# Class-token path: input load list, store completion semaphores and h1b signalling reworked

A Trainium2 kernel in raw Bass, reviewed for correctness before it was run.

## The reference

~~~python
import numpy as np
import jax
import jax.numpy as jnp
def _softmax(x, axis=-1):
    return jax.nn.softmax(x, axis=axis)
def _gelu(x):
    return jax.nn.gelu(x, approximate=True)
def _silu(x):
    return jax.nn.silu(x)
def _sigmoid(x):
    return jax.nn.sigmoid(x)
def _layernorm(x, axis=-1, eps=1e-05):
    m = jnp.mean(x, axis=axis, keepdims=True)
    v = jnp.var(x, axis=axis, keepdims=True)
    return (x - m) / jnp.sqrt(v + eps)
def _scatter_add(tgt, idx, src, axis=0):
    return tgt.at[idx].add(src)
def _segment_sum(src, seg, n):
    return jax.ops.segment_sum(src, seg, n)
kernel_name = 'mk_vit_tower_cls_d1_tok_img768_r4_eb0aac'
def setup_inputs(seed: int=0):
    np.random.seed(seed)
    _w = jnp.asarray
    def _rec_inputs():
        import jax
        import jax.numpy as jnp
        _rk = jax.random.key(seed)
        x = -0.000596345 + 1.00056 * jax.random.normal(jax.random.fold_in(_rk, 1), (64, 3, 128, 128), jnp.float32)
        cls_tok = 0.02 * jax.random.normal(jax.random.fold_in(_rk, 5), (1, 1, 192), jnp.float32)
        return (x, cls_tok)
    x, cls_tok = _rec_inputs()
    def _L0_tok_setup():
        import jax, jax.numpy as jnp
        import numpy as np
        IMG = 128
        P = 16
        ND = IMG // P
        N = ND * ND
        INF = 3 * P * P
        ATT = 192
        HID = 768
        OUT = 192
        B = 64
        EPS = 1e-05
        def _forward(x, Wq, bq, Wk, bk, Wv, bv, ln_g, ln_b, p1_w, p1_b, w0, b0, w1, b1, w2, b2, w3, b3, w4, b4, p2_w, p2_b):
            b_ = x.shape[0]
            flat = x.reshape(b_, 3, ND, P, ND, P).transpose(0, 2, 4, 1, 3, 5).reshape(b_, N, INF)
            q = jnp.einsum('bnf,nfd->bnd', flat, Wq) + bq
            k = jnp.einsum('bnf,nfd->bnd', flat, Wk) + bk
            v = jnp.einsum('bnf,nfd->bnd', flat, Wv) + bv
            scores = jnp.einsum('bnd,cnd->nbc', q, k) / jnp.sqrt(jnp.float32(ATT))
            attn = jnp.einsum('nbc,cnd->bnd', jax.nn.softmax(scores, axis=-1), v)
            mu = attn.mean(-1, keepdims=True)
            var = ((attn - mu) ** 2).mean(-1, keepdims=True)
            ln = (attn - mu) / jnp.sqrt(var + EPS) * ln_g + ln_b
            att = ln + flat @ p1_w + p1_b
            h = att @ w0 + b0
            h = h @ w1 + b1
            h = h @ w2 + b2
            h = h @ w3 + b3
            h = h @ w4 + b4
            proj = h + att @ p2_w + p2_b
            return jax.nn.softmax(proj, axis=2)
        key = jax.random.key(seed)
        ks = jax.random.split(key, 24)
        w = lambda k, shape: jax.random.normal(k, shape, jnp.float32) * 0.02
        return {'x': jax.random.normal(ks[0], (B, 3, IMG, IMG), jnp.float32), 'Wq': w(ks[1], (N, INF, ATT)), 'bq': w(ks[2], (N, ATT)), 'Wk': w(ks[3], (N, INF, ATT)), 'bk': w(ks[4], (N, ATT)), 'Wv': w(ks[5], (N, INF, ATT)), 'bv': w(ks[6], (N, ATT)), 'ln_g': jnp.ones((ATT,), jnp.float32), 'ln_b': jnp.zeros((ATT,), jnp.float32), 'p1_w': w(ks[7], (INF, ATT)), 'p1_b': w(ks[8], (ATT,)), 'w0': w(ks[9], (ATT, HID)), 'b0': w(ks[10], (HID,)), 'w1': w(ks[11], (HID, HID)), 'b1': w(ks[12], (HID,)), 'w2': w(ks[13], (HID, HID)), 'b2': w(ks[14], (HID,)), 'w3': w(ks[15], (HID, HID)), 'b3': w(ks[16], (HID,)), 'w4': w(ks[17], (HID, OUT)), 'b4': w(ks[18], (OUT,)), 'p2_w': w(ks[19], (ATT, OUT)), 'p2_b': w(ks[20], (OUT,))}
    _L0_tok_all = _L0_tok_setup()
    _L0_tok_in = {k: v for k, v in _L0_tok_all.items() if k in ('Wq', 'bq', 'Wk', 'bk', 'Wv', 'bv', 'ln_g', 'ln_b', 'p1_w', 'p1_b', 'w0', 'b0', 'w1', 'b1', 'w2', 'b2', 'w3', 'b3', 'w4', 'b4', 'p2_w', 'p2_b')}
    del _L0_tok_all
    def _L0_attn_setup():
        import jax, jax.numpy as jnp
        import numpy as np
        D_MODEL = 192
        D_STATE = 16
        BATCH = 2
        SEQLEN = 512
        key = jax.random.key(seed)
        ks = jax.random.split(key, 8)
        s = 0.02
        return {'x': jax.random.normal(ks[0], (BATCH, SEQLEN, D_MODEL), dtype=jnp.float32), 'log_lambda': jax.random.uniform(ks[1], (D_MODEL, D_STATE), dtype=jnp.float32), 'Wd': jax.random.normal(ks[2], (D_MODEL, D_MODEL), dtype=jnp.float32) * s, 'bd': jax.random.normal(ks[3], (D_MODEL,), dtype=jnp.float32) * s, 'WB': jax.random.normal(ks[4], (D_STATE, D_MODEL), dtype=jnp.float32) * s, 'WC': jax.random.normal(ks[5], (D_STATE, D_MODEL), dtype=jnp.float32) * s, 'Wout': jax.random.normal(ks[6], (D_MODEL, D_MODEL * D_STATE), dtype=jnp.float32) * s, 'bout': jax.random.normal(ks[7], (D_MODEL,), dtype=jnp.float32) * s}
    _L0_attn_all = _L0_attn_setup()
    _L0_attn_in = {k: v for k, v in _L0_attn_all.items() if k in ('log_lambda', 'Wd', 'bd', 'WB', 'WC', 'Wout', 'bout')}
    del _L0_attn_all
    def _L0_ffn_setup():
        import jax, jax.numpy as jnp
        import numpy as np
        ACT_SCALE = 0.02
        W_SCALE = 0.01
        EFF_SCALE = ACT_SCALE * W_SCALE
        B, S, D, M = (8, 1024, 192, 192)
        key = jax.random.key(seed)
        kx, kw, kb = jax.random.split(key, 3)
        x = jax.random.normal(kx, (B, S, D), dtype=jnp.float32)
        weight_t = jax.random.randint(kw, (D, M), -128, 128, dtype=jnp.int32).astype(jnp.int8)
        bias = jax.random.normal(kb, (M,), dtype=jnp.float32)
        return {'x': x, 'weight_t': weight_t, 'bias': bias}
    _L0_ffn_all = _L0_ffn_setup()
    _L0_ffn_in = {k: v for k, v in _L0_ffn_all.items() if k in ('weight_t', 'bias')}
    del _L0_ffn_all
    return {'x': x, 'cls_tok': cls_tok, 'L0_tok_Wq': _L0_tok_in['Wq'], 'L0_tok_bq': _L0_tok_in['bq'], 'L0_tok_Wk': _L0_tok_in['Wk'], 'L0_tok_bk': _L0_tok_in['bk'], 'L0_tok_Wv': _L0_tok_in['Wv'], 'L0_tok_bv': _L0_tok_in['bv'], 'L0_tok_ln_g': _L0_tok_in['ln_g'], 'L0_tok_ln_b': _L0_tok_in['ln_b'], 'L0_tok_p1_w': _L0_tok_in['p1_w'], 'L0_tok_p1_b': _L0_tok_in['p1_b'], 'L0_tok_w0': _L0_tok_in['w0'], 'L0_tok_b0': _L0_tok_in['b0'], 'L0_tok_w1': _L0_tok_in['w1'], 'L0_tok_b1': _L0_tok_in['b1'], 'L0_tok_w2': _L0_tok_in['w2'], 'L0_tok_b2': _L0_tok_in['b2'], 'L0_tok_w3': _L0_tok_in['w3'], 'L0_tok_b3': _L0_tok_in['b3'], 'L0_tok_w4': _L0_tok_in['w4'], 'L0_tok_b4': _L0_tok_in['b4'], 'L0_tok_p2_w': _L0_tok_in['p2_w'], 'L0_tok_p2_b': _L0_tok_in['p2_b'], 'L0_attn_log_lambda': _L0_attn_in['log_lambda'], 'L0_attn_Wd': _L0_attn_in['Wd'], 'L0_attn_bd': _L0_attn_in['bd'], 'L0_attn_WB': _L0_attn_in['WB'], 'L0_attn_WC': _L0_attn_in['WC'], 'L0_attn_Wout': _L0_attn_in['Wout'], 'L0_attn_bout': _L0_attn_in['bout'], 'L0_ffn_weight_t': _L0_ffn_in['weight_t'], 'L0_ffn_bias': _L0_ffn_in['bias']}
def reference(x, cls_tok, L0_tok_Wq, L0_tok_bq, L0_tok_Wk, L0_tok_bk, L0_tok_Wv, L0_tok_bv, L0_tok_ln_g, L0_tok_ln_b, L0_tok_p1_w, L0_tok_p1_b, L0_tok_w0, L0_tok_b0, L0_tok_w1, L0_tok_b1, L0_tok_w2, L0_tok_b2, L0_tok_w3, L0_tok_b3, L0_tok_w4, L0_tok_b4, L0_tok_p2_w, L0_tok_p2_b, L0_attn_log_lambda, L0_attn_Wd, L0_attn_bd, L0_attn_WB, L0_attn_WC, L0_attn_Wout, L0_attn_bout, L0_ffn_weight_t, L0_ffn_bias):
    import jax
    import jax.numpy as jnp
    def _L0_tok_ref(x, Wq, bq, Wk, bk, Wv, bv, ln_g, ln_b, p1_w, p1_b, w0, b0, w1, b1, w2, b2, w3, b3, w4, b4, p2_w, p2_b):
        import jax, jax.numpy as jnp
        import numpy as np
        IMG = 128
        P = 16
        ND = IMG // P
        N = ND * ND
        INF = 3 * P * P
        ATT = 192
        HID = 768
        OUT = 192
        B = 64
        EPS = 1e-05
        def _forward(x, Wq, bq, Wk, bk, Wv, bv, ln_g, ln_b, p1_w, p1_b, w0, b0, w1, b1, w2, b2, w3, b3, w4, b4, p2_w, p2_b):
            b_ = x.shape[0]
            flat = x.reshape(b_, 3, ND, P, ND, P).transpose(0, 2, 4, 1, 3, 5).reshape(b_, N, INF)
            q = jnp.einsum('bnf,nfd->bnd', flat, Wq) + bq
            k = jnp.einsum('bnf,nfd->bnd', flat, Wk) + bk
            v = jnp.einsum('bnf,nfd->bnd', flat, Wv) + bv
            scores = jnp.einsum('bnd,cnd->nbc', q, k) / jnp.sqrt(jnp.float32(ATT))
            attn = jnp.einsum('nbc,cnd->bnd', jax.nn.softmax(scores, axis=-1), v)
            mu = attn.mean(-1, keepdims=True)
            var = ((attn - mu) ** 2).mean(-1, keepdims=True)
            ln = (attn - mu) / jnp.sqrt(var + EPS) * ln_g + ln_b
            att = ln + flat @ p1_w + p1_b
            h = att @ w0 + b0
            h = h @ w1 + b1
            h = h @ w2 + b2
            h = h @ w3 + b3
            h = h @ w4 + b4
            proj = h + att @ p2_w + p2_b
            return jax.nn.softmax(proj, axis=2)
        return _forward(x, Wq, bq, Wk, bk, Wv, bv, ln_g, ln_b, p1_w, p1_b, w0, b0, w1, b1, w2, b2, w3, b3, w4, b4, p2_w, p2_b)
    def _L0_attn_ref(x, log_lambda, Wd, bd, WB, WC, Wout, bout):
        import jax, jax.numpy as jnp
        import numpy as np
        D_MODEL = 192
        D_STATE = 16
        BATCH = 2
        SEQLEN = 512
        B, L, D = x.shape
        N = log_lambda.shape[1]
        lam = jax.nn.softplus(log_lambda)
        delta = jax.nn.softplus(jnp.einsum('bld,ed->ble', x, Wd) + bd)
        Bt = jnp.einsum('bld,nd->bln', x, WB)
        Ct = jnp.einsum('bld,nd->bln', x, WC)
        A_d = jnp.exp(-delta[..., None] * lam)
        B_d = delta[..., None] * Bt[:, :, None, :]
        def step(h, inp):
            a, b, c = inp
            h = a * h + b
            y = h * c[:, None, :]
            return (h, y)
        h0 = jnp.zeros((B, D, N), dtype=x.dtype)
        xs = (jnp.swapaxes(A_d, 0, 1), jnp.swapaxes(B_d, 0, 1), jnp.swapaxes(Ct, 0, 1))
        _, ys = jax.lax.scan(step, h0, xs)
        flat = jnp.swapaxes(ys, 0, 1).reshape(B, L, D * N)
        out = jnp.einsum('blk,dk->bld', flat, Wout) + bout
        return out
    def _L0_ffn_ref(x, weight_t, bias):
        import jax, jax.numpy as jnp
        import numpy as np
        ACT_SCALE = 0.02
        W_SCALE = 0.01
        EFF_SCALE = ACT_SCALE * W_SCALE
        B, S, D, M = (8, 1024, 192, 192)
        orig_shape = x.shape
        x_flat = x.reshape(-1, orig_shape[-1])
        x_int8 = jnp.clip(jnp.round(x_flat / ACT_SCALE), -128, 127).astype(jnp.int8)
        acc_i32 = jnp.matmul(x_int8, weight_t, preferred_element_type=jnp.int32)
        out = acc_i32.astype(jnp.float32) * jnp.float32(EFF_SCALE) + bias
        return out.reshape(orig_shape[:-1] + (M,))
    h = _L0_tok_ref(x, L0_tok_Wq, L0_tok_bq, L0_tok_Wk, L0_tok_bk, L0_tok_Wv, L0_tok_bv, L0_tok_ln_g, L0_tok_ln_b, L0_tok_p1_w, L0_tok_p1_b, L0_tok_w0, L0_tok_b0, L0_tok_w1, L0_tok_b1, L0_tok_w2, L0_tok_b2, L0_tok_w3, L0_tok_b3, L0_tok_w4, L0_tok_b4, L0_tok_p2_w, L0_tok_p2_b)
    h = jnp.concatenate([jnp.broadcast_to(cls_tok, (h.shape[0], 1, h.shape[2])), h], axis=1)
    h = h + _L0_attn_ref(_layernorm(h, axis=-1), L0_attn_log_lambda, L0_attn_Wd, L0_attn_bd, L0_attn_WB, L0_attn_WC, L0_attn_Wout, L0_attn_bout)
    h = h + _L0_ffn_ref(_layernorm(h, axis=-1), L0_ffn_weight_t, L0_ffn_bias)
    return h
_drawn_inputs = setup_inputs
def setup_inputs(seed=0):
    import zlib
    import numpy as np
    out = dict(_drawn_inputs(seed))
    spreads = {'L0_tok_ln_g': (1.0, 0.2), 'L0_tok_ln_b': (0.0, 0.1)}
    factors = {'L0_tok_bq': 5.496,
     'L0_tok_bk': 8.0,
     'L0_tok_p1_b': 3.159,
     'L0_tok_b0': 6.351,
     'L0_tok_b1': 4.019,
     'L0_tok_b2': 2.669,
     'L0_attn_bd': 5.963}
    for name, (base, spread) in spreads.items():
        noise = np.random.default_rng([zlib.crc32(name.encode()), seed]).standard_normal(out[name].shape)
        drawn = base * np.exp(spread * noise) if base else spread * noise
        out[name] = jnp.asarray(drawn.astype(out[name].dtype))
    for name, factor in factors.items():
        out[name] = (out[name] * factor).astype(out[name].dtype)
    return out
~~~

## The kernel before

This version passed the check below.

Parts that the change does not touch are left out, as marked.

~~~python
from contextlib import ExitStack
import concourse.bass as bass
from concourse import mybir
ALU = mybir.AluOpType
ACT = mybir.ActivationFunctionType
F32 = mybir.dt.float32
F32R = mybir.dt.float32r
BF16 = mybir.dt.bfloat16
AXX = mybir.AxisListType.X
NB = 64
NPATCH = 64
KT = 6
D = 192
DH = 96
NS = 16
NT = D * NS // 128
QKV = 3 * D
TP = 8
SEG = TP + 1
CH = TP * NB
NPAIR = NPATCH // 2
NCH = NPATCH // TP
EPS = 1e-5
MAGIC = 12582912.0
ATT_SCALE = 1.0 / float(D) ** 0.5
EFF = 0.02 * 0.01
PER_STEP = [[0, 0, 0, 0, 0, 2], [1, 1, 1, 1, 1, 2], [1, 1, 1, 1, 1, 2], [1, 1, 1, 1, 2, 2]]
# ... lines 28 to 36 left out
TILES = tile_plan()
def wait(eng, sem, value):
    if isinstance(value, int) and value <= 0:
        return
    eng.wait_ge(sem, value)
def vit_tower(nc, a, out):
    with ExitStack() as ctx:
        def sb(name, shape, dt=F32):
            return ctx.enter_context(nc.sbuf_tensor(name, shape, dt))
        def psum(name, shape):
            return ctx.enter_context(nc.psum_tensor(name, shape, F32))
        def sem(name):
            return ctx.enter_context(nc.semaphore(name))
        PF = KT * D
        SLOT = 2 * KT * QKV
        wbuf = sb("wbuf", [128, PF + 2 * SLOT])
        xring = sb("xring", [128, 2, KT, 128])
        bv_ring = sb("bv_ring", [128, 2, D])
        bqk = sb("bqk", [DH, NPAIR, 4, 2])
        wout = sb("wout", [128, NT, D])
        h_last = sb("h_last", [128, NT, NB])
# ... lines 58 to 69 left out
        ones_row = sb("ones_row", [1, 128])
        h0 = sb("h0", [128, 4, D])
        resid = sb("resid", [128, 4, D])
        h1 = sb("h1", [128, 4, D])
        h1b = sb("h1b", [128, 4, D])
        qk_sb = sb("qk_sb", [128, 2 * D])
        qkT_sb = sb("qkT_sb", [DH, 4, 2, NB])
# ... lines 77 to 83 left out
        e_sb = sb("e_sb", [128, D])
        xs = sb("xs", [128, D])
        xn = sb("xn", [128, D])
        q8 = sb("q8", [128, D], BF16)
        q8T = sb("q8T", [DH, 2, 128], BF16)
        o_sb = sb("o_sb", [128, 2, D])
        wdT = sb("wdT", [DH, 2, D])
        wbT = sb("wbT", [DH, 2, 2, NS])
        wbc = sb("wbc", [DH, 2, 2, 8, NS])
# ... lines 93 to 98 left out
        bout_bc = sb("bout_bc", [128, D])
        bffn_bc = sb("bffn_bc", [128, D])
        bd = sb("bd", [DH, 2])
        lam = sb("lam", [128, 2, NT])
# ... lines 103 to 121 left out
        WSQ = KT * KT * 128
# ... lines 123 to 127 left out
        m3 = sb("m3", [128, KT, D])
        p1t = y_buf[0:DH].rearrange("p a t b -> p (a t b)").rearrange("p (h k) -> p h k", h=2)
        pf = wbuf[:, 0:PF].rearrange("p (k n) -> p k n", k=KT)
        ps_qk = psum("ps_qk", [128, 512])
        ps_vp = [psum(f"ps_vp{i}", [128, 512]) for i in range(2)]
        ps_att = psum("ps_att", [128, 512])
        ps_rep = [psum(f"ps_rep{i}", [128, 512]) for i in range(2)]
        ps_out = [psum(f"ps_out{i}", [128, 512]) for i in range(2)]
        PROJ = slice(0, D)
        VCOL = slice(D, 2 * D)
        names = """small_loaded wout_loaded w34_loaded w2_loaded w1_loaded w0_loaded p1_loaded
        ident_ready consts_ready ident_bf_ready wbc_ready spread_ready w8_ready abuf_zero lnsum_ready
        lam_abs lam_exp lam_ln neglam_ready m4_ps m4_ready m3_ps m3_ready m2_ps m2_ready weff_ps weff_sum weff_ready g_ready
        pf_ps pf_ready crow_ps crow_ready crow_sum cbc_ps cbc_ready
        cls_rep_ps cls_h cls_y_ready cls_last_ready cls_out_ps cls_res
        qkv_done qk_ready v_ready qkT_ps qkT_ready score_ps score_max score_bias score_exp score_rinv
        probT_ps probT_ready attn_ps attn_ready attn_stats attn_mv attn_var attn_rstd xhat_ready xhatT_ps xhatT_ready
        proj_ps z_ready z_max z_exp z_rinv h0_ready h0_stats h0_mv h0_var h0_rstd xs_ready xsT_ps xsT_ready
        wd_ps relu_ready abs_ready dexp_ready dln_ready delta_ready dhi_ready dlo_ready b_ps c_ps b_ready c_ready
        rep_ps decay_ready input_ready carry_in h_ready carry_out y_ready y_used
        resid_ready h1_ready h1b_ready ffn_stats ffn_mv ffn_var ffn_rstd xn_ready x50_ready clip_ready q8_ready
        q8T_ps q8T_ready ffn_ps o_ready""".split()
        S = {n: sem(n) for n in names}
        w_loaded = [sem(f"w_loaded{i}") for i in range(2)]
        bv_loaded = [sem(f"bv_loaded{i}") for i in range(2)]
        stored = [sem(f"stored{i}") for i in range(2)]
        cls_stored = sem("cls_stored")
        block = ctx.enter_context(nc.Block())
        def steps(c):
            return (isinstance(c, int) and not c < NCH, isinstance(c, int) and not 1 <= c <= NCH,
                    isinstance(c, int) and not 2 <= c <= NCH + 1)
        def flags(c, q):
            no_front, no_scan, no_ffn = steps(c)
            front, scan, ffn = not no_front, not no_scan, not no_ffn
            load = front and not (isinstance(c, int) and 4 * c + q + 1 >= NPAIR)
            prev = front if q else scan
            return front, scan, ffn, load, prev
        def bodies(eng, body):
            body(0)
            body(1)
            with eng.Fori(2, NCH - 1) as c:
                body(c)
            for c in range(NCH - 1, NCH + 2):
                body(c)
        N_SMALL = 17
        @block.sync
        def _(sp):
            small = [(ident_bcast_dst, src) for ident_bcast_dst, src in (
                (brow[:, 0, :], a["b4"]), (brow[:, 1, :], a["p2b"]),
                (xs[0:NB, :], a["cls"].partition_broadcast(NB)) , (wdT[:, :, :], a["wdT"]),
                (wbT[:, :, :, :], a["wbT"]), (bd[:, :], a["bd"]), (lam[:, 0, :], a["loglam"]),
                (lnp[:, 0, :], a["ln_g"]), (lnp[:, 1, :], a["ln_b"]), (lnp[:, 2, :], a["p1_b"]),
                (bcols[:, :, :], a["bcols"]), (p2w[:, :, :], a["p2w"]), (w8i[:, :, :], a["w8"]),
                (bqk[:, :, :, :], a["bqk"]),
                (bout_bc[:, :], a["bout"].partition_broadcast(128)), (bffn_bc[:, :], a["bffn"].partition_broadcast(128)),
                (h0[0:NB, 0, :], a["cls"].partition_broadcast(NB)))]
            assert len(small) == N_SMALL
            for dst, src in small[0:2]:
                sp.dma_start(dst, src).then_inc(S["small_loaded"], 16)
            sp.dma_start(w3t, a["w3t"]).then_inc(S["w34_loaded"], 16)
            sp.dma_start(w4, a["w4"]).then_inc(S["w34_loaded"], 16)
            for dst, src in small[2:]:
                sp.dma_start(dst, src).then_inc(S["small_loaded"], 16)
            sp.dma_start(w2t, a["w2t"]).then_inc(S["w2_loaded"], 16)
            sp.dma_start(w0t, a["w0t"]).then_inc(S["w0_loaded"], 16)
            sp.dma_start(p1t, a["p1t"]).then_inc(S["p1_loaded"], 16)
            wait(sp, S["m4_ps"], KT)
            sp.dma_start(w1t, a["w1t"]).then_inc(S["w1_loaded"], 16)
            sp.dma_start(wout[:, :, :], a["wout"]).then_inc(S["wout_loaded"], 16)
            def load_pair(n, parity):
                wait(sp, S["qkv_done"], n - 1)
                w = slot(1 - parity).rearrange("p (e n) -> p e n", e=1)
                sp.dma_start(w, a["w"][:, bass.ds(n, 1), :]).then_inc(w_loaded[parity], 16)
                sp.dma_start(xring[:, parity:parity + 1, :, :].rearrange("p o k t -> p o (k t)"),
                             a["x"][:, bass.ds(n, 1), :]).then_inc(w_loaded[parity], 16)
                wait(sp, S["v_ready"], n - 1)
                for e in range(2):
                    sp.dma_start(bv_ring[64 * e:64 * e + 64, parity:parity + 1, :],
                                 a["bv"][bass.ds(2 * n + e, 1), :].partition_broadcast(NB)).then_inc(bv_loaded[parity], 16)
            wait(sp, S["m3_ps"], KT)
            load_pair(0, 0)
            wait(sp, S["weff_ps"], 2)
            wait(sp, S["crow_ps"], 1)
            load_pair(1, 1)
            wait(sp, S["o_ready"], 1)
            sp.dma_start(out[:, 0, :], o_sb[0:NB, 1, :]).then_inc(cls_stored, 16)
            def body(c):
                for q in range(4):
                    front, scan, ffn, load, prev = flags(c, q)
                    if load and not (isinstance(c, int) and 4 * c + q + 2 >= NPAIR):
                        load_pair(4 * c + q + 2, q % 2)
                    if ffn:
                        n = 4 * (c - 2) + q
                        wait(sp, S["o_ready"], n + 2)
                        for e in range(2):
                            sp.dma_start(out[:, bass.ds(2 * n + 1 + e, 1), :].rearrange("b o d -> b (o d)"),
                                         o_sb[64 * e:64 * e + 64, q % 2, :]).then_inc(stored[q % 2], 16)
            bodies(sp, body)
            sp.wait_ge(cls_stored, 16)
            for i in range(2):
                sp.wait_ge(stored[i], 32 * NPAIR // 2)
        @block.tensor
        def _(pe):
            mm = nc.tensor.matmul
            def loose(o, l, r, start, stop):
                return mm(o, l, r, start=start, stop=stop, skip_group_check=True)
            def fold(wt, m, sem_ps, ready, evacuated):
                for i in range(KT):
                    if i >= 2:
                        wait(pe, evacuated, i - 1)
                    for j in range(KT):
                        last = mm(ps_rep[i % 2][:, 0:D], wt[:, j, i * 128:(i + 1) * 128], m[:, j, :],
                                  start=(j == 0), stop=(j == KT - 1))
                    last.then_inc(sem_ps, 1)
            def fold_bias(layer, m, first):
                for j in range(KT):
                    mm(ps_out[0][0:1, 0:D], bcols[:, layer, j:j + 1], m[:, j, :], start=(first and j == 0), stop=False)
            wait(pe, S["w34_loaded"], 32)
            wait(pe, S["small_loaded"], 16 * N_SMALL)
            fold(w3t, w4, S["m4_ps"], None, S["m4_ready"])
            fold_bias(3, w4, True)
            wait(pe, S["w2_loaded"], 16)
            wait(pe, S["m4_ready"], KT)
            fold(w2t, m4, S["m3_ps"], None, S["m3_ready"])
            fold_bias(2, m4, False)
            wait(pe, S["w1_loaded"], 16)
            wait(pe, S["m3_ready"], KT)
# ... lines 255 to 279 left out
            mm(ps_out[1][:, 0:D], ones_row[:, :], brow[:, 3, :], start=True, stop=True).then_inc(S["cbc_ps"], 1)
            def transpose2(dst, src, ready, width):
                for h in range(2):
                    last = nc.tensor.transpose(dst[0:DH, h * 128:h * 128 + width], src[0:width, h * DH:(h + 1) * DH],
                                               ident[0:width, 0:width])
                last.then_inc(ready, 1)
            def prologue_delta(tokens, width):
                for h in range(2):
                    for k in range(2):
                        last = mm(ps_rep[h][0:DH, 0:width], wdT[:, k, h * DH:(h + 1) * DH], tokens(k),
                                  start=(k == 0), stop=(k == 1))
                    last.then_inc(S["wd_ps"], 1)
# ... lines 292 to 298 left out
            wait(pe, S["ident_ready"], 3)
            transpose2(ps_att, xs, S["xsT_ps"], NB)
            wait(pe, S["xsT_ready"], 1)
            wait(pe, S["pf_ready"], KT)
# ... lines 303 to 336 left out
            def qkv(c, q, k):
# ... lines 338 to 345 left out
                for what in range(2):
                    for e in range(2):
                        x = xring[:, par, k, 64 * e:64 * e + 64]
                        at = base + (e * KT + k) * QKV
                        rows = slice(64 * e, 64 * e + 64)
                        if what == 0:
                            last = loose(ps_qk[rows, 0:2 * D], x, wbuf[:, at:at + 2 * D], k == 0, k == KT - 1)
# ... lines 353 to 362 left out
            def body(c):
                for q in range(4):
# ... lines 365 to 368 left out
                    def rep(j):
                        T = T0 + j
# ... lines 371 to 388 left out
                    for k in range(KT):
# ... lines 390 to 422 left out
                        if k == 2 and prev:
                            wait(pe, S["xs_ready"], n + 1)
                            if front:
                                wait(pe, S["probT_ready"], n + 1)
                            transpose2(ps_att, xs, S["xsT_ps"], 128)
                        if k == 3 and scan and q == 0:
                            def tokens(i):
# ... lines 430 to 435 left out
                            elif c == 1:
                                wait(pe, S["cls_res"], 1)
                            prologue_bc(tokens, CH)
                        if ffn and k == 5:
# ... lines 440 to 461 left out
        def _(act):
            fn = nc.scalar.activation
            for i, name in enumerate(("m4", "m3", "m2")):
                dst = (m4, m3, m4)[i]
                for k in range(KT):
# ... lines 467 to 469 left out
                    fn(dst[:, k, :], ps_rep[k % 2][:, 0:D], ACT.Copy).then_inc(S[f"{name}_ready"], 1)
            wait(act, S["small_loaded"], 16 * N_SMALL)
            fn(lam[:, 1, :], lam[:, 0, :], ACT.Abs).then_inc(S["lam_abs"], 1)
            wait(act, S["lam_abs"], 1)
# ... lines 474 to 479 left out
            def xsT_copy(i, col, width):
                wait(act, S["xsT_ps"], i)
                src = ps_att[0:DH, 0:256].rearrange("p (h t) -> p h t", h=2)[:, :, 0:width]
                fn(xsT[:, :, col:col + width], src, ACT.Copy).then_inc(S["xsT_ready"], 1)
            def prologue(i, width):
                for h in range(2):
# ... lines 486 to 503 left out
            def q8T_copy(u, width):
                wait(act, S["q8T_ps"], u)
                src = ps_att[0:DH, 0:256].rearrange("p (h t) -> p h t", h=2)[:, :, 0:width]
                fn(q8T[:, :, 0:width], src, ACT.Copy).then_inc(S["q8T_ready"], 1)
            xsT_copy(1, 0, NB)
            prologue(0, NB)
# ... lines 510 to 515 left out
            def body(c):
                for q in range(4):
# ... lines 518 to 521 left out
                    def decay(j):
                        T = T0 + j
                        wait(act, S["rep_ps"], T + 1)
                        wait(act, S["h_ready"], T - 1)
                        dst = a_buf[:, j % 2, :].rearrange("p (b t) -> p b t", t=SEG)[:, :, 1:SEG]
                        src = ps_rep[j % 2][:, :].rearrange("p (b t) -> p b t", t=TP)
                        fn(dst, src, ACT.Exp, scale=neglam[:, j:j + 1]).then_inc(S["decay_ready"], 1)
                    for k in range(KT):
                        if front and k == 1:
                            for e in range(2):
                                rows = slice(64 * e, 64 * e + 64)
                                wait(act, S["score_bias"], n + 1)
                                wait(act, S["score_rinv"], n)
# ... lines 535 to 566 left out
        def _(dve):
            v = nc.vector
            def stats(i, src, rows, src_sem, st_sem, mv_sem, count):
                wait(dve, src_sem, count)
                v.bn_stats(st6[rows, i, :], src).then_inc(st_sem, 1)
                wait(dve, S["consts_ready"], 4)
                wait(dve, st_sem, count)
                v.bn_aggr(mv[rows, i, :], st6[rows, i, :]).then_inc(mv_sem, 1)
            def normalise(i, dst, src, rows, rstd_sem, count):
                wait(dve, rstd_sem, count)
                return v.tensor_scalar(dst, src, mv[rows, i, 0:1], rstd[rows, i:i + 1], ALU.subtract, ALU.mult)
            v.memset(a_buf[:, :, :], 0.0).then_inc(S["abuf_zero"], 1)
            v.memset(ones_row[:, :], 1.0).then_inc(S["consts_ready"], 1)
            wait(dve, S["small_loaded"], 16 * N_SMALL)
            for i in range(2):
                v.tensor_copy(wbc[:, :, i, :, :], wbT[:, :, i, :].unsqueeze(2).to_broadcast([DH, 2, 8, NS])).then_inc(S["wbc_ready"], 1)
# ... lines 583 to 585 left out
            v.tensor_copy(spread[:, :, :].rearrange("p j (c n) -> p (j c) n", n=NS),
                          ident[0:DH, 0:DH].unsqueeze(2).to_broadcast([DH, DH, NS])).then_inc(S["spread_ready"], 1)
            v.tensor_tensor(lnp[:, 3, :], lnp[:, 1, :], lnp[:, 2, :], ALU.add).then_inc(S["lnsum_ready"], 1)
            wait(dve, S["lam_ln"], 1)
            v.scalar_tensor_tensor(lam[:, 1, :], lam[:, 0, :], 0.0, lam[:, 1, :], ALU.max, ALU.add).then_inc(S["lam_ln"], 1)
            wait(dve, S["lam_ln"], 2)
            v.tensor_scalar(neglam[:, :], lam[:, 1, :], -1.0, None, ALU.mult).then_inc(S["neglam_ready"], 1)
            for h in range(2):
                wait(dve, S["weff_ps"], h + 1)
                v.tensor_tensor(weff[:, h, :], ps_rep[h][0:DH, 0:D], p2w[:, h, :], ALU.add).then_inc(S["weff_ready"], 1)
            for h in range(2):
                wait(dve, S["weff_ready"], h + 1)
                v.tensor_scalar(gw[:, h, :], weff[:, h, :], lnp[:, 0, h:h + 1], None, ALU.mult).then_inc(S["g_ready"], 1)
            v.tensor_tensor(brow[:, 2, :], brow[:, 0, :], brow[:, 1, :], ALU.add).then_inc(S["crow_ready"], 1)
            wait(dve, S["crow_ps"], 1)
            wait(dve, S["crow_ready"], 1)
            v.tensor_tensor(brow[:, 3, :], ps_out[0][0:1, 0:D], brow[:, 2, :], ALU.add).then_inc(S["crow_sum"], 1)
            wait(dve, S["cbc_ps"], 1)
            v.tensor_copy(cbc[:, :], ps_out[1][:, 0:D]).then_inc(S["cbc_ready"], 1)
            rows = slice(0, NB)
            v.tensor_copy(xn[rows, :], h0[rows, 0, :]).then_inc(S["h0_ready"], 1)
            stats(1, h0[rows, 0, :], rows, S["h0_ready"], S["h0_stats"], S["h0_mv"], 1)
            normalise(1, xs[rows, :], h0[rows, 0, :], rows, S["h0_rstd"], 1).then_inc(S["xs_ready"], 1)
            def prologue(i, width):
                for h in range(2):
                    wait(dve, S["wd_ps"], 2 * i + h + 1)
                    v.tensor_scalar(delta[:, h, 0:width], ps_rep[h][0:DH, 0:width], bd[:, h:h + 1], 0.0,
                                    ALU.add, ALU.max).then_inc(S["relu_ready"], 1)
                for h in range(2):
                    wait(dve, S["dln_ready"], 2 * i + h + 1)
                    v.tensor_tensor(delta[:, h, 0:width], delta[:, h, 0:width], dexp[:, h, 0:width],
                                    ALU.add).then_inc(S["delta_ready"], 1)
                for h in range(2):
                    wait(dve, S["dhi_ready"], 2 * i + h + 1)
                    v.tensor_tensor(d_lo[:, h, 0:width], delta[:, h, 0:width], d_hi[:, h, 0:width].bitcast(F32),
                                    ALU.subtract).then_inc(S["dlo_ready"], 1)
            prologue(0, NB)
            wait(dve, S["cls_rep_ps"], 1)
            wait(dve, S["b_ready"], 1)
            wait(dve, S["c_ready"], 1)
            v.tensor_scalar(cls_y[:, 0, :], ps_rep[0][:, 0:2 * NT:2], b_rep[:, 0:1], None, ALU.mult).then_inc(S["cls_h"], 1)
            wait(dve, S["cls_h"], 1)
            v.tensor_scalar(cls_y[:, 1, :], cls_y[:, 0, :], c_rep[:, 0:1], None, ALU.mult).then_inc(S["cls_y_ready"], 1)
            v.tensor_copy(h_last[:, :, :], cls_y[:, 0, :].unsqueeze(2).to_broadcast([128, NT, NB])).then_inc(S["cls_last_ready"], 1)
            def quantise_stats(u, src, rows):
                stats(2, src, rows, S["h1_ready"], S["ffn_stats"], S["ffn_mv"], u)
            def quantise(u, src, rows):
                normalise(2, xn[rows, :], src, rows, S["ffn_rstd"], u).then_inc(S["xn_ready"], 1)
                wait(dve, S["xn_ready"], u)
                v.tensor_scalar(xn[rows, :], xn[rows, :], 50.0, 127.0, ALU.mult, ALU.min).then_inc(S["x50_ready"], 1)
                wait(dve, S["x50_ready"], u)
                v.tensor_scalar(xn[rows, :], xn[rows, :], -128.0, MAGIC, ALU.max, ALU.add).then_inc(S["clip_ready"], 1)
                wait(dve, S["clip_ready"], u)
                wait(dve, S["q8T_ps"], u - 1)
                v.tensor_scalar(q8[rows, :], xn[rows, :], MAGIC, None, ALU.subtract).then_inc(S["q8_ready"], 1)
            wait(dve, S["cls_out_ps"], 1)
            v.tensor_tensor(h1[rows, 0, :], ps_out[0][rows, 0:D], h0[rows, 0, :], ALU.add).then_inc(S["cls_res"], 1)
            wait(dve, S["cls_res"], 1)
            v.tensor_tensor(h1[rows, 0, :], h1[rows, 0, :], bout_bc[rows, :], ALU.add).then_inc(S["h1_ready"], 1)
            wait(dve, S["h1_ready"], 1)
            v.tensor_tensor(h1b[rows, 0, :], h1[rows, 0, :], bffn_bc[rows, :], ALU.add).then_inc(S["cls_res"], 1)
            quantise_stats(1, h1[rows, 0, :], rows)
            quantise(1, h1[rows, 0, :], rows)
            wait(dve, S["ffn_ps"], 1)
            wait(dve, S["cls_res"], 2)
            v.scalar_tensor_tensor(o_sb[rows, 1, :], ps_att[rows, 0:D], EFF, h1b[rows, 0, :],
                                   ALU.mult, ALU.add).then_inc(S["o_ready"], 1)
            def body(c):
                for q in range(4):
                    front, scan, ffn, load, prev = flags(c, q)
                    n = 4 * c + q
                    u = 4 * (c - 2) + q + 2
                    T0 = NT * (c - 1)
                    everyone = slice(0, 128)
                    def tile(j):
                        T = T0 + j
                        seg = lambda t: t.rearrange("p (b t) -> p b t", t=SEG)[:, :, 1:SEG]
                        db, h = db_buf[:, j % 2, :], h_buf[:, j % 2, :]
                        steps_of = lambda t: t.rearrange("p (b t) -> p b t", t=TP)
                        wait(dve, S["decay_ready"], T + 1)
                        wait(dve, S["b_ready"], c + 1)
                        v.tensor_tensor(seg(db), steps_of(ps_rep[j % 2][:, :]), steps_of(b_rep[:, :]),
                                        ALU.mult).then_inc(S["input_ready"], 1)
                        wait(dve, S["input_ready"], T + 1)
                        wait(dve, S["carry_in"], T + 1)
                        wait(dve, S["carry_out"], T - 1)
                        v.tensor_tensor_scan(h, a_buf[:, j % 2, :], db, 0.0, ALU.mult, ALU.add).then_inc(S["h_ready"], 1)
                        wait(dve, S["h_ready"], T + 1)
                        wait(dve, S["c_ready"], c + 1)
                        wait(dve, S["y_used"], T - 2)
                        v.tensor_tensor(y_buf[:, j % 3, :, :].rearrange("p t b -> p b t"), seg(h), steps_of(c_rep[:, :]),
                                        ALU.mult).then_inc(S["y_ready"], 1)
                    for k in range(KT):
                        if k == 0 and q == 0 and ffn:
                            wait(dve, S["y_used"], T0)
                            wait(dve, S["resid_ready"], c - 1)
                            wait(dve, S["h1b_ready"], c - 2)
                            for i in range(4):
                                v.tensor_tensor(h1[:, i, :], ps_out[i // 2][:, (i % 2) * D:(i % 2 + 1) * D],
                                                resid[:, i, :], ALU.add).then_inc(S["h1_ready"], 1)
                        if front and k == 0:
                            wait(dve, S["qkT_ps"], n + 1)
                            wait(dve, S["score_ps"], n)
                            bias = bqk[:, bass.ds(n, 1), :, :].rearrange("p o i e -> p (o i e)").unsqueeze(2).to_broadcast([DH, 8, NB])
                            v.tensor_tensor(qkT_sb[:, :, :, :].rearrange("p i e b -> p (i e) b"),
                                            ps_att[0:DH, :].rearrange("p (i b) -> p i b", b=NB), bias,
                                            ALU.add).then_inc(S["qkT_ready"], 1)
                        if prev and k == 0:
                            wait(dve, S["z_exp"], n)
                            v.reciprocal(z_stat[:, 2:3], z_stat[:, 1:2]).then_inc(S["z_rinv"], 1)
                            wait(dve, S["z_rinv"], n)
                            if q != 0:
                                wait(dve, S["resid_ready"], c)
                            else:
                                wait(dve, S["resid_ready"], c - 1)
                            hq = h0[:, (q - 1) % 4, :]
                            v.tensor_scalar(hq, e_sb[:, :], z_stat[:, 2:3], None, ALU.mult).then_inc(S["h0_ready"], 1)
                            stats(1, hq, everyone, S["h0_ready"], S["h0_stats"], S["h0_mv"], n + 1)
                        if front and k == 0:
                            par = q % 2
                            wait(dve, S["qkv_done"], n + 1)
                            wait(dve, bv_loaded[par], 32 * (2 * c + q // 2 + 1))
                            wait(dve, S["attn_ps"], n)
                            v.tensor_tensor(v_sb[:, :], ps_vp[par][:, VCOL], bv_ring[:, par, :], ALU.add).then_inc(S["v_ready"], 1)
                        if front and k == 1:
                            wait(dve, S["score_ps"], n + 1)
# ... lines 712 to 714 left out
                        if prev and k == 1:
                            wait(dve, S["xsT_ps"], n)
                            normalise(1, xs[:, :], h0[:, (q - 1) % 4, :], everyone, S["h0_rstd"], n + 1).then_inc(S["xs_ready"], 1)
                        if front and k == 2:
                            wait(dve, S["score_exp"], 2 * n + 2)
                            v.reciprocal(s_stat[:, 3:4], s_stat[:, 2:3]).then_inc(S["score_rinv"], 1)
                        if ffn and k == 2:
                            quantise_stats(u, h1[:, q, :], everyone)
                        if front and k == 3:
                            wait(dve, S["attn_ps"], n + 1)
                            wait(dve, S["score_rinv"], n + 1)
                            v.tensor_scalar(attn[:, :], ps_att[:, 0:D], s_stat[:, 3:4], None, ALU.mult).then_inc(S["attn_ready"], 1)
                            stats(0, attn[:, :], everyone, S["attn_ready"], S["attn_stats"], S["attn_mv"], n + 1)
                        if scan and q == 0 and k == 3:
                            prologue(c, CH)
                        if front and k == 4:
                            normalise(0, xhat[:, :], attn[:, :], everyone, S["attn_rstd"], n + 1).then_inc(S["xhat_ready"], 1)
                        if ffn and k == 4:
                            quantise(u, h1[:, q, :], everyone)
                        if front and k == 5:
                            wait(dve, S["proj_ps"], n + 1)
                            wait(dve, S["z_exp"], n)
                            v.tensor_tensor(z_sb[:, :], ps_vp[q % 2][:, PROJ], cbc[:, :], ALU.add).then_inc(S["z_ready"], 1)
                            wait(dve, S["z_ready"], n + 1)
                            v.tensor_reduce(z_stat[:, 0:1], z_sb[:, :], AXX, ALU.max, negate=True).then_inc(S["z_max"], 1)
                        if scan:
                            for j in TILES[q][k]:
                                tile(j)
                    if ffn:
                        wait(dve, S["ffn_ps"], u)
                        wait(dve, S["h1b_ready"], c - 1)
                        wait(dve, stored[q % 2], 32 * (2 * (c - 2) + q // 2))
                        if q == 1:
                            wait(dve, cls_stored, 16)
                        v.scalar_tensor_tensor(o_sb[:, q % 2, :], ps_att[:, 0:D], EFF, h1b[:, q, :],
                                               ALU.mult, ALU.add).then_inc(S["o_ready"], 1)
            bodies(dve, body)
        @block.gpsimd
        def _(pool):
            g = nc.gpsimd
            g.memset(ident[:, :], 0.0).then_inc(S["ident_ready"], 1)
            g.memset(prob[:, :], 0.0).then_inc(S["ident_ready"], 1)
            wait(pool, S["ident_ready"], 2)
            g.affine_select(out=ident[:, :], in_=ident[:, :], compare_op=ALU.not_equal, fill=1.0, base=0,
                            pattern=[[-1, 128]], channel_multiplier=1).then_inc(S["ident_ready"], 1)
            g.memset(neghalf[:, :], -0.5).then_inc(S["consts_ready"], 1)
            g.memset(eps[:, :], EPS).then_inc(S["consts_ready"], 1)
            g.memset(ones[:, :], 1.0).then_inc(S["consts_ready"], 1)
            def inverse_deviation(i, rows, mv_sem, var_sem, rstd_sem, count):
                wait(pool, mv_sem, count)
                g.tensor_tensor(ve[rows, i:i + 1], mv[rows, i, 1:2], eps[rows, :], ALU.add).then_inc(var_sem, 1)
                wait(pool, var_sem, count)
                g.tensor_tensor(rstd[rows, i:i + 1], ve[rows, i:i + 1], neghalf[rows, :], ALU.pow).then_inc(rstd_sem, 1)
            everyone = slice(0, 128)
            wait(pool, S["consts_ready"], 4)
            inverse_deviation(1, slice(0, NB), S["h0_mv"], S["h0_var"], S["h0_rstd"], 1)
            inverse_deviation(2, slice(0, NB), S["ffn_mv"], S["ffn_var"], S["ffn_rstd"], 1)
            def body(c):
                for q in range(4):
                    front, scan, ffn, load, prev = flags(c, q)
# ... lines 775 to 777 left out
                    def carry_in(j):
                        T = T0 + j
# ... lines 780 to 784 left out
                    def carry_out(j):
                        T = T0 + j
# ... lines 787 to 789 left out
                    for k in range(KT):
                        if prev and k == 0:
                            inverse_deviation(1, everyone, S["h0_mv"], S["h0_var"], S["h0_rstd"], n + 1)
                        if k == 0 and q == 0:
                            if ffn:
                                wait(pool, S["h1_ready"], 4 * (c - 1) + 1)
                                wait(pool, S["o_ready"], u - 1)
                                g.tensor_tensor(h1b[:, :, :], h1[:, :, :], bffn_bc[:, :].unsqueeze(1).to_broadcast([128, 4, D]),
                                                ALU.add).then_inc(S["h1b_ready"], 1)
                            if scan:
                                wait(pool, S["h0_ready"], n + 1)
                                wait(pool, S["small_loaded"], 16 * N_SMALL)
                                g.tensor_tensor(resid[:, :, :], h0[:, :, :], bout_bc[:, :].unsqueeze(1).to_broadcast([128, 4, D]),
                                                ALU.add).then_inc(S["resid_ready"], 1)
                        if ffn and k == 2:
                            inverse_deviation(2, everyone, S["ffn_mv"], S["ffn_var"], S["ffn_rstd"], u)
# ... lines 806 to 815 left out
def kernel(**inputs):
# ... lines 817 to 822 left out
    x = t["x"].reshape(NB, 3, TP, 16, TP, 16).transpose(1, 3, 5, 2, 4, 0)
    x = x.reshape(KT, 128, NPAIR, 2 * NB).transpose(1, 2, 0, 3).reshape(128, NPAIR, KT * 128)
    w = np.concatenate([t["tok_Wq"], t["tok_Wk"], t["tok_Wv"]], axis=2)
    w = w.reshape(NPAIR, 2, KT, 128, QKV).transpose(3, 0, 1, 2, 4).reshape(128, NPAIR, 2 * KT * QKV)
    bqk = np.stack([t["tok_bq"], t["tok_bk"]]).reshape(2, NPAIR, 2, 2, DH).transpose(4, 1, 0, 3, 2).reshape(DH, NPAIR, 4, 2)
    wb = np.stack([t["attn_WB"], t["attn_WC"]]).transpose(2, 0, 1)
    data = {
        "x": x, "w": w, "bqk": bqk, "bv": t["tok_bv"],
        "cls": t["cls_tok"].reshape(D), "wdT": rows(t["attn_Wd"].T, DH), "wbT": rows(wb, DH),
        "bd": rows(t["attn_bd"], DH), "loglam": rows(t["attn_log_lambda"].reshape(-1)),
        "ln_g": rows(t["tok_ln_g"], DH), "ln_b": rows(t["tok_ln_b"], DH), "p1_b": rows(t["tok_p1_b"], DH),
# ... lines 834 to 842 left out
    for name, value in data.items():
        value = np.ascontiguousarray(value)
        arrays[f"in_{name}"] = value
        aps[name] = nc.dram_tensor(f"in_{name}", value.shape, mybir.dt.from_np(value.dtype), kind="ExternalInput").ap()
    out = nc.dram_tensor("tower_out", (NB, NPATCH + 1, D), F32, kind="ExternalOutput").ap()
# ... lines 848 to 851 left out
~~~

## The change

The change trims the bookkeeping around the class token. It drops a load of the class token into `xs`, which the layernorm overwrites anyway. It also removes the dedicated `cls_stored` semaphore by sending the class-row store as two 32-partition halves, one counted on each `stored` semaphore. The class-token write of `h1b` now signals `h1b_ready` instead of a second `cls_res`, so that semaphore counts every version of `h1b`. All dependent waits are shifted by the extra increment.

~~~diff
--- before.py
+++ after.py
@@ -150,9 +150,8 @@
         S = {n: sem(n) for n in names}
         w_loaded = [sem(f"w_loaded{i}") for i in range(2)]
         bv_loaded = [sem(f"bv_loaded{i}") for i in range(2)]
         stored = [sem(f"stored{i}") for i in range(2)]
-        cls_stored = sem("cls_stored")
         block = ctx.enter_context(nc.Block())
         def steps(c):
             return (isinstance(c, int) and not c < NCH, isinstance(c, int) and not 1 <= c <= NCH,
                     isinstance(c, int) and not 2 <= c <= NCH + 1)
@@ -168,20 +167,20 @@
             with eng.Fori(2, NCH - 1) as c:
                 body(c)
             for c in range(NCH - 1, NCH + 2):
                 body(c)
-        N_SMALL = 17
+        N_SMALL = 16
         @block.sync
         def _(sp):
-            small = [(ident_bcast_dst, src) for ident_bcast_dst, src in (
+            small = [
                 (brow[:, 0, :], a["b4"]), (brow[:, 1, :], a["p2b"]),
-                (xs[0:NB, :], a["cls"].partition_broadcast(NB)) , (wdT[:, :, :], a["wdT"]),
+                (wdT[:, :, :], a["wdT"]),
                 (wbT[:, :, :, :], a["wbT"]), (bd[:, :], a["bd"]), (lam[:, 0, :], a["loglam"]),
                 (lnp[:, 0, :], a["ln_g"]), (lnp[:, 1, :], a["ln_b"]), (lnp[:, 2, :], a["p1_b"]),
                 (bcols[:, :, :], a["bcols"]), (p2w[:, :, :], a["p2w"]), (w8i[:, :, :], a["w8"]),
                 (bqk[:, :, :, :], a["bqk"]),
                 (bout_bc[:, :], a["bout"].partition_broadcast(128)), (bffn_bc[:, :], a["bffn"].partition_broadcast(128)),
-                (h0[0:NB, 0, :], a["cls"].partition_broadcast(NB)))]
+                (h0[0:NB, 0, :], a["cls"].partition_broadcast(NB))]
             assert len(small) == N_SMALL
             for dst, src in small[0:2]:
                 sp.dma_start(dst, src).then_inc(S["small_loaded"], 16)
             sp.dma_start(w3t, a["w3t"]).then_inc(S["w34_loaded"], 16)
@@ -209,9 +208,11 @@
             wait(sp, S["weff_ps"], 2)
             wait(sp, S["crow_ps"], 1)
             load_pair(1, 1)
             wait(sp, S["o_ready"], 1)
-            sp.dma_start(out[:, 0, :], o_sb[0:NB, 1, :]).then_inc(cls_stored, 16)
+            for i in range(2):
+                half = slice(32 * i, 32 * i + 32)
+                sp.dma_start(out[half, 0, :], o_sb[half, 1, :]).then_inc(stored[i], 16)
             def body(c):
                 for q in range(4):
                     front, scan, ffn, load, prev = flags(c, q)
                     if load and not (isinstance(c, int) and 4 * c + q + 2 >= NPAIR):
@@ -222,11 +223,10 @@
                         for e in range(2):
                             sp.dma_start(out[:, bass.ds(2 * n + 1 + e, 1), :].rearrange("b o d -> b (o d)"),
                                          o_sb[64 * e:64 * e + 64, q % 2, :]).then_inc(stored[q % 2], 16)
             bodies(sp, body)
-            sp.wait_ge(cls_stored, 16)
             for i in range(2):
-                sp.wait_ge(stored[i], 32 * NPAIR // 2)
+                sp.wait_ge(stored[i], 32 * NPAIR // 2 + 16)
         @block.tensor
         def _(pe):
             mm = nc.tensor.matmul
             def loose(o, l, r, start, stop):
@@ -642,13 +642,13 @@
             v.tensor_tensor(h1[rows, 0, :], ps_out[0][rows, 0:D], h0[rows, 0, :], ALU.add).then_inc(S["cls_res"], 1)
             wait(dve, S["cls_res"], 1)
             v.tensor_tensor(h1[rows, 0, :], h1[rows, 0, :], bout_bc[rows, :], ALU.add).then_inc(S["h1_ready"], 1)
             wait(dve, S["h1_ready"], 1)
-            v.tensor_tensor(h1b[rows, 0, :], h1[rows, 0, :], bffn_bc[rows, :], ALU.add).then_inc(S["cls_res"], 1)
+            v.tensor_tensor(h1b[rows, 0, :], h1[rows, 0, :], bffn_bc[rows, :], ALU.add).then_inc(S["h1b_ready"], 1)
             quantise_stats(1, h1[rows, 0, :], rows)
             quantise(1, h1[rows, 0, :], rows)
             wait(dve, S["ffn_ps"], 1)
-            wait(dve, S["cls_res"], 2)
+            wait(dve, S["h1b_ready"], 1)
             v.scalar_tensor_tensor(o_sb[rows, 1, :], ps_att[rows, 0:D], EFF, h1b[rows, 0, :],
                                    ALU.mult, ALU.add).then_inc(S["o_ready"], 1)
             def body(c):
                 for q in range(4):
@@ -678,9 +678,9 @@
                     for k in range(KT):
                         if k == 0 and q == 0 and ffn:
                             wait(dve, S["y_used"], T0)
                             wait(dve, S["resid_ready"], c - 1)
-                            wait(dve, S["h1b_ready"], c - 2)
+                            wait(dve, S["h1b_ready"], c - 1)
                             for i in range(4):
                                 v.tensor_tensor(h1[:, i, :], ps_out[i // 2][:, (i % 2) * D:(i % 2 + 1) * D],
                                                 resid[:, i, :], ALU.add).then_inc(S["h1_ready"], 1)
                         if front and k == 0:
@@ -741,12 +741,12 @@
                             for j in TILES[q][k]:
                                 tile(j)
                     if ffn:
                         wait(dve, S["ffn_ps"], u)
-                        wait(dve, S["h1b_ready"], c - 1)
-                        wait(dve, stored[q % 2], 32 * (2 * (c - 2) + q // 2))
+                        wait(dve, S["h1b_ready"], c)
+                        wait(dve, stored[q % 2], 32 * (2 * (c - 2) + q // 2) + 16)
                         if q == 1:
-                            wait(dve, cls_stored, 16)
+                            wait(dve, stored[0], 16)
                         v.scalar_tensor_tensor(o_sb[:, q % 2, :], ps_att[:, 0:D], EFF, h1b[:, q, :],
                                                ALU.mult, ALU.add).then_inc(S["o_ready"], 1)
             bodies(dve, body)
         @block.gpsimd
~~~

## The check

The check is the build for the chip, then a run in the instruction-level simulator with its race detector on. The run must end, and the outputs must be finite and agree with the reference within bounds. The ways it can end:

A. it passes
B. a data race: two accesses to the same memory (SBUF, PSUM or DRAM) that nothing orders, a PSUM bank conflict among them
C. a semaphore race: a wait that different increments can meet, or an increment or clear that is not ordered with a wait and can change what the wait sees
D. deadlock or hang: instructions wait on each other for ever, whether the build finds the cycle, the simulator stops, or the run times out
E. NaN or inf turns up in an output or on the way
F. wrong values: finite, but they differ from the reference by more than the check allows
G. a read of memory that was never written or still holds another tile's data, or an access out of bounds
H. the build refuses the kernel: no space, an operand or instruction that the hardware rules do not allow, or a check of the builder such as low-precision accumulation
I. the chip stops the program with an error

## The review, before the run

**`stored[0]`, `stored[1]` (least trust).** These now mix the class-row halves (+16 each) with the patch stores (+32 per trip).
- Before trip (c, q), the same parity has had 2*(c-2)+q//2 trips. The wait `32 * (2 * (c - 2) + q // 2) + 16` therefore asks for everything issued so far. At c=2 the values are 16, 16, 48, 48. At c=3, q=0 the value is 80 = 16+64.
- SP issues trip n's stores only after `wait(sp, S["o_ready"], n + 2)`, and DVE raises that count after its own `stored` wait. No later store can fill an earlier count.
- The pair `e` of one trip is mutually unordered, but no wait lands between its two increments.
- The final wait is 32*32//2+16 = 528 per parity, from 16 trips of 32 plus 16. The semaphores already reached 512.

**The extra wait `wait(dve, stored[0], 16)` at q==1.** At c=2 the trip-0 stores may be in flight on `stored[0]`, so in isolation the value 16 could come from either kind of store. However, DVE already waited for `stored[0]` ≥ 16 at q=0, when only the class half had been issued. Trip 0's stores were released by the `o_ready` that follows that wait, so the class increment is ordered before them. The repeated wait is already met and adds nothing. In later trips it is stale and harmless. Only a detector that ignores earlier waits could object.

**`o_sb[:, 1, :]` reuse.** The two class DMAs read partitions 0:32 and 32:64. DVE's first overwrite, at n=1, follows `stored[1]` ≥ 16 directly and `stored[0]` ≥ 16 from q=0. Both halves are covered. The DRAM rows `out[half, 0, :]` are disjoint from each other and from rows 2n+1+e, and the shapes are [32, 192] on both sides.

**`h1b_ready`.** There is one DVE increment in the prologue, then one Pool increment per chunk c=2..9, for a total of 9.
- The prologue wait for 1 can be met only by DVE. Pool's first increment needs `h1_ready` ≥ 5, which DVE reaches later.
- The guard on overwriting `h1` is now `c - 1`: 1 at c=2 (already true), 2 at c=3 (Pool's c=2 read is finished).
- The end-of-trip wait is `c`: 2 at c=2, 9 at c=9. Both match, and no value runs past the total.
- Pool overwrites `h1b` after `wait(pool, S["o_ready"], u - 1)`, which is 1 at c=2, so the class-token read is over.
- Two engines raising one semaphore in a fixed order already occurs in `lam_ln` (ACT, then DVE).

**`cls_res`.** It now ends at 1. The visible remaining waits, in DVE and in PE at c=1, ask for 1. A wait for 2 in an omitted line would hang, but the second increment only marked `h1b`, which only DVE consumes.

**Deadlock.** The new wait at c=2, q=0 needs a store that SP issues before its body loop, after `o_ready` ≥ 1. DVE raised that in its prologue. No cycle is formed.

**Input list.** Counting entries: b4, p2b, wdT, wbT, bd, lam, three lnp rows, bcols, p2w, w8, bqk, bout, bffn, h0 gives 16. This matches `N_SMALL` and the assert, and visible waits use `16 * N_SMALL`.

**`xs` without its load.** `normalise(1, xs[rows, :], h0[rows, 0, :], ...)` writes rows 0:64 before raising `xs_ready`. The class token comes from `h0`, which is still loaded. Later transposes of 128 rows follow a full-height `normalise`. A read of the loaded `xs` before that write would already have raced with DVE in the passing version.

**Build and numerics.** The symbolic waits are the same affine form as before plus a constant. No arithmetic changes, and PSUM use and matmul flags are untouched.

Chances: A 88%, B 2%, C 5%, D 2%, E 0.5%, F 0.5%, G 1%, H 0.5%, I 0.5%.
Forecast: A.

## The result

The version passed the check.

## Why

The version passed, and the counts below agree with that. These are the places most likely to break.

**Mixed counts on `stored`.** Each semaphore now gets 16 from one class-row half and 32 per trip of its parity.
- The wait `32 * (2 * (c - 2) + q // 2) + 16` asks for everything issued so far: 16, 16, 48, 48 at c = 2 for q = 0 to 3.
- SP issues the stores of trip n only after `wait(sp, S["o_ready"], n + 2)`. DVE raises that count after its own `stored` wait, so a later store cannot fill an earlier count.
- At the end SP waits for `32 * NPAIR // 2 + 16` = 528, which is 16 trips of 32 plus 16.
- The slip of leaving out the `+ 16` would make the wait at c = 2, q = 2 ask for 32. The class half and one of trip 0's two stores would reach that, and DVE could overwrite `o_sb[:, 0, :]` while the other store still reads it. Not run.

**Class rows in `o_sb[:, 1, :]`.** Partitions 32:64 are covered at q = 1 by `stored[1]` ≥ 16. Partitions 0:32 count on `stored[0]`. DVE waited for 16 there at q = 0, when only the class half had been issued, so `wait(dve, stored[0], 16)` at q = 1 repeats a met order.

**`h1b_ready`.** DVE raises it once in the prologue, and Pool raises it once for each c from 2 to 9, nine in all.
- The last wait, `wait(dve, S["h1b_ready"], c)` at c = 9, asks for 9.
- Pool's first increment follows its wait for `h1_ready` ≥ 5, and the prologue leaves that semaphore at 1. Only DVE's own increment can therefore meet the prologue wait for 1.
- Had the end-of-trip wait stayed at `c - 1`, it would ask for 1 at c = 2. DVE's own increment has already met that, so this wait would no longer order DVE's read of `h1b[:, q, :]` after Pool's write. What would remain is Pool's program order, in which the `h1b` add comes before the `rstd` that DVE waits for in `quantise`; the evidence does not show whether that would be enough. Not run.
- The guard before `h1` is overwritten would survive the same slip. At c = 3 the value 2 was already waited for at the end of the trips of c = 2.
- Had the class increment stayed on `cls_res`, Pool alone would raise `h1b_ready`. The first wait on it for 1, in the prologue or at the guard of c = 2, comes before DVE raises `h1_ready` to the 5 that Pool needs, so the run would have hung there. Not run.

**`cls_res`.** It now ends at 1, and the printed waits ask for 1. A remaining wait for 2 would have hung, and the run ended.

**Input list.** Two entries plus fourteen give 16, which equals `N_SMALL`, so the waits ask for 256. With `N_SMALL` left at 17, `assert len(small) == N_SMALL` would have stopped the build. Not run.

**`xs`.** `normalise(1, xs[rows, :], h0[rows, 0, :], ...)` writes the 64 rows, and its source `h0` is still loaded. The run raised no complaint about unwritten memory.

The evidence does not settle whether the repeated `stored[0]` wait is needed by the race detector, since no run leaves it out. It also gives no timing for either version.

## On a chip

A chip run is not shown. The Trainium skill's page "DMA: Bandwidth & Descriptors" says two DMAs in flight on one semaphore can fill each other's count, and that only the full increment means all the data has landed. The shifted `stored` waits ask for every increment issued so far, so they do not rely on completion order; the repeated `stored[0]` wait for 16 does not ask for that and leans on the q = 0 wait before it. Real timing and numerics on silicon remain open.

## The review in hindsight

The forecast was right. The deciding step was the check that the shifted `stored` wait asks for "everything issued so far", joined to the point that SP's `o_ready` wait keeps later stores from filling an earlier count. The same care closed `wait(dve, stored[0], 16)`: taken alone its value is ambiguous, but the q = 0 wait had already settled it.

One inference was looser than it reads. The review says a read of the loaded `xs` before the `normalise` write "would already have raced with DVE in the passing version". A reader could have been ordered after the load through `small_loaded` and before DVE's write through some other semaphore, and then nothing would have raced. The stronger ground is that `xs_ready` is raised by that write and that `h0` carries the class token. The result did not turn on this.

## What to carry to other kernels

When two kinds of DMA issued by one engine (SP here) come to share a semaphore, it is enough for the waits on it to check that each wait not already met by an earlier wait of the same engine asks for every increment issued so far and that something holds back later increments until that wait has passed. The Trainium skill's page "DMA: Bandwidth & Descriptors" explains why a partial sum does not say which transfer landed. When an increment moves to another semaphore, recount every wait on both over all trips, the last trip included, and find which wait truly orders the data and which only repeats it.
